# A change to a kernel

A Trainium2 kernel in Tile for eight cores. Each change is traced through the code before it is run; then its result is given, and at the end why.

## The inputs

From the reference program:

~~~python
kernel_name = 'mk_flamingo_gated_d2_seqx_r8_33f818'
~~~

The reference program's inputs, by name, type and shape, before any split over the cores:

~~~text
x: bfloat16 [64, 64, 128]
ctx_1024: bfloat16 [64, 64, 128]
g_xattn: bfloat16 [2]
g_ffn: bfloat16 [2]
L0_xattn_Wg: bfloat16 [128, 8]
L0_xattn_bg: bfloat16 [8]
L0_xattn_W1: bfloat16 [8, 128, 512]
L0_xattn_b1: bfloat16 [8, 512]
L0_xattn_W2: bfloat16 [8, 512, 128]
L0_xattn_b2: bfloat16 [8, 128]
L0_ffn_gate_w: bfloat16 [32, 128]
L0_ffn_gate_bias: bfloat16 [32]
L0_ffn_w_gate: bfloat16 [32, 64, 128]
L0_ffn_w_up: bfloat16 [32, 64, 128]
L0_ffn_w_down: bfloat16 [32, 128, 64]
L0_ffn_sh_gate: bfloat16 [128, 128]
L0_ffn_sh_up: bfloat16 [128, 128]
L0_ffn_sh_down: bfloat16 [128, 128]
L1_xattn_W_Q: bfloat16 [128, 128]
L1_xattn_b_Q: bfloat16 [128]
L1_xattn_W_K: bfloat16 [128, 128]
L1_xattn_b_K: bfloat16 [128]
L1_xattn_W_V: bfloat16 [128, 128]
L1_xattn_b_V: bfloat16 [128]
L1_xattn_W_O: bfloat16 [128, 128]
L1_xattn_b_O: bfloat16 [128]
L1_ffn_W1: bfloat16 [512, 128]
L1_ffn_b1: bfloat16 [512]
L1_ffn_W2: bfloat16 [128, 512]
L1_ffn_b2: bfloat16 [128]
~~~

## The kernel

This version passes the check below.

~~~python
import contextlib
import concourse.bass as bass
import concourse.tile as tile
from concourse import mybir
from concourse.masks import make_identity
from concourse.kernels.custom_comms.mesh import tile_mesh_allgather_device
BF = mybir.dt.bfloat16
HF = mybir.dt.float16
F32 = mybir.dt.float32
ALU = mybir.AluOpType
ACT = mybir.ActivationFunctionType
AX = mybir.AxisListType
GROUPS = [list(range(8))]
BIG = 3.0e38
NH = 2
TH = 2
HT = 256
NB = 4
def input_shard_spec():
    ax = ("core_a", "core_b", "hbm")
    return {"x": (ax, None, None), "ctx_1024": (ax, None, None)}
def kernel(tc, ins, outs):
    nc = tc.nc
    ins = {k: v[tuple(slice(None) for _ in v.shape)] for k, v in ins.items()}
    out = outs[0][:, :, :]
    with contextlib.ExitStack() as st:
        cst = st.enter_context(tc.sbuf_pool(name="cst", bufs=1))
        wk = st.enter_context(tc.sbuf_pool(name="wk", bufs=2))
        pbig = st.enter_context(tc.psum_pool(name="pbig", bufs=5))
        psm = st.enter_context(tc.psum_pool(name="psm", bufs=1))
        pya = st.enter_context(tc.psum_pool(name="pya", bufs=2))
        def big():
            return pbig.tile([128, 512], F32, name="big", tag="big")
        def bigt(dt=F32):
            return pbig.tile([128, 512 if dt == F32 else 1024], dt, name="bigt", tag="big")
        def sm(dt=F32):
            return psm.tile([128, 512 if dt == F32 else 1024], dt, name="sm", tag="sm")
        def yacc():
            y = pya.tile([128, 512], F32, name="yacc", tag="yacc")
            return y[:, 0:HT].rearrange("p (t d) -> p t d", d=128)
        def yt():
            return pya.tile([128, 1024], HF, name="yt", tag="yacc")
        def c(shape, dt, name):
            return cst.tile(shape, dt, name=name, tag=name)
        def w(shape, dt, name, bufs=None):
            return wk.tile(shape, dt, name=name, tag=name, bufs=bufs)
        V, S, G, PE, SP = nc.vector, nc.scalar, nc.gpsimd, nc.tensor, nc.sync
        man = contextlib.ExitStack()
        man.enter_context(tc.manual_schedule(engines={mybir.EngineType.Pool}))
        ctx_s = c([128, NH, TH, 128], BF, "ctx_s")
        SP.dma_start(out=ctx_s[:], in_=ins["ctx_1024"].rearrange("b s d -> (b s) d").rearrange("(h p t) d -> p h t d", h=NH, t=TH))
        x_s = c([128, NH, TH, 128], BF, "x_s")
        SP.dma_start(out=x_s[:], in_=ins["x"].rearrange("b s d -> (b s) d").rearrange("(h p t) d -> p h t d", h=NH, t=TH))
        wg_s = c([128, 8], BF, "wg_s")
        S.dma_start(out=wg_s[:], in_=ins["L0_xattn_Wg"])
        brow = c([1, 4, 128], BF, "brow")
        S.dma_start(out=brow[0:1, 0, 0:8], in_=ins["L0_xattn_bg"].unsqueeze(0))
        w1 = c([128, 8, 512], BF, "w1")
        w1p = c([128, 8, 512], HF, "w1p")
        for g in range(4):
            SP.dma_start(out=w1[:, 2 * g:2 * g + 2, :], in_=ins["L0_xattn_W1"][2 * g:2 * g + 2].rearrange("e d f -> d e f"))
        G.dma_start(out=w1p[127:128, :, :], in_=ins["L0_xattn_b1"].unsqueeze(0))
        kx = c([128, NH * NB, 16, 64], HF, "kx")
        vb = c([128, 32, 3, 2, 8], HF, "vb")
        oneb = c([128, 3, 2, 8], HF, "oneb")
        sel = c([16, 16, 64], HF, "sel")
        onesrow = c([1, 128], BF, "onesrow")
        V.memset(onesrow[:], 1.0)
        dummy = c([128, 2], F32, "dummy")
        V.memset(dummy[:], 0.0)
        S.activation(out=dummy[:, 1:2], in_=dummy[:, 0:1], func=ACT.Exp)
        ident = c([128, 128], BF, "ident")
        make_identity(nc, ident[:])
        tm = c([128, 128], BF, "tm")
        G.affine_select(out=tm[:], in_=ident[:], compare_op=ALU.not_equal, fill=-1.0, base=-127, pattern=[[0, 128]], channel_multiplier=1)
        identh = c([128, 128], HF, "identh")
        make_identity(nc, identh[:])
        mhalf = c([128, TH], F32, "mhalf")
        V.memset(mhalf[:], -0.5)
        m8b = c([128, NH * TH, 8], F32, "m8b")
        V.memset(m8b[:], BIG)
        g8b = [c([128, TH, 8], F32, "g8b%d" % h) for h in range(NH)]
        for h in range(NH):
            V.memset(g8b[h][:], BIG)
        b2r = c([128, 128], BF, "b2r")
        V.memset(b2r[:], 0.0)
        V.memset(kx[:, 0:2].rearrange("p b h k -> p (b h k)").bitcast(F32), 0.0)
        g_s = c([128, 4], BF, "g_s")
        S.dma_start(out=g_s[:, 0:2], in_=ins["g_xattn"].partition_broadcast(128))
        S.dma_start(out=g_s[:, 2:4], in_=ins["g_ffn"].partition_broadcast(128))
        w2 = c([128, 32, 128], BF, "w2")
        w2v = ins["L0_xattn_W2"].rearrange("e f d -> (e f) d").rearrange("(p c) d -> p c d", c=32)
        SP.dma_start(out=w2[:, 0:8, :], in_=w2v[:, 0:8, :])
        SP.dma_start(out=w2[:, 8:32, :], in_=w2v[:, 8:32, :])
        SP.dma_start(out=b2r[0:128:16, :], in_=ins["L0_xattn_b2"])
        gw_s = c([32, 128], BF, "gw_s")
        SP.dma_start(out=gw_s[:], in_=ins["L0_ffn_gate_w"])
        gb_s = c([128, 32], BF, "gb_s")
        SP.dma_start(out=gb_s[:], in_=ins["L0_ffn_gate_bias"].partition_broadcast(128))
        wgn = c([128, 17, 128], BF, "wgn")
        wun = c([128, 17, 128], BF, "wun")
        wdn = c([128, 2048], BF, "wdn")
        wdsn = c([128, 128], BF, "wdsn")
        SP.dma_start(out=wgn[:, 0:16, :], in_=ins["L0_ffn_w_gate"].rearrange("e i d -> (e i) d").rearrange("(p c) d -> p c d", c=16))
        SP.dma_start(out=wun[:, 0:16, :], in_=ins["L0_ffn_w_up"].rearrange("e i d -> (e i) d").rearrange("(p c) d -> p c d", c=16))
        SP.dma_start(out=wgn[:, 16, :], in_=ins["L0_ffn_sh_gate"])
        SP.dma_start(out=wun[:, 16, :], in_=ins["L0_ffn_sh_up"])
        SP.dma_start(out=wdsn[:], in_=ins["L0_ffn_sh_down"])
        SP.dma_start(out=wdn[:].rearrange("p (e i) -> p e i", i=64), in_=ins["L0_ffn_w_down"].rearrange("e h i -> h e i"))
        wqkvo = c([128, 4, 128], BF, "wqkvo")
        for i, n in enumerate(("W_K", "W_V", "W_Q", "W_O")):
            SP.dma_start(out=wqkvo[:, i, :], in_=ins["L1_xattn_" + n])
        cols = c([128, 8], BF, "cols")
        SP.dma_start(out=brow[0:1, 3, :], in_=ins["L1_xattn_b_V"].unsqueeze(0))
        for i, n in enumerate(("b_K", "b_Q")):
            SP.dma_start(out=cols[:, i:i + 1], in_=ins["L1_xattn_" + n].unsqueeze(1))
        SP.dma_start(out=cols[:, 4:8], in_=ins["L1_ffn_b1"].rearrange("(p c) -> p c", c=4))
        f1n = c([128, 512], BF, "f1n")
        SP.dma_start(out=f1n[:], in_=ins["L1_ffn_W1"].rearrange("(p c) d -> p (c d)", c=4))
        f2n = c([128, 512], BF, "f2n")
        SP.dma_start(out=f2n[:], in_=ins["L1_ffn_W2"])
        SP.dma_start(out=brow[0:1, 1, :], in_=ins["L1_xattn_b_O"].unsqueeze(0))
        SP.dma_start(out=brow[0:1, 2, :], in_=ins["L1_ffn_b2"].unsqueeze(0))
        def transposes(dst, srcs, evac, get=None):
            dt = srcs[0].dtype
            idt = ident if dt == BF else identh
            p = (get or sm)(dt)
            pv = p[:].rearrange("p (n m) -> p n m", m=128)
            k, m = srcs[0].shape
            for i, s in enumerate(srcs):
                PE.transpose(out=pv[0:m, i, 0:k], in_=s, identity=idt[0:k, 0:k])
            evac(dst, pv[0:m, 0:len(srcs), 0:k])
        ev_dve = lambda o, i: V.tensor_copy(out=o, in_=i)
        ev_act = lambda o, i: S.copy(out=o, in_=i)
        ctxT = c([128, NH, TH, 128], BF, "ctxT")
        transposes(ctxT[:].rearrange("p h t m -> p (h t) m"), [ctx_s[:, h, t, :] for h in range(NH) for t in range(TH)], ev_dve)
        NT = NH * TH
        lgp = sm()
        lgv = lgp[:, 0:NT * 8].rearrange("p (t e) -> p t e", e=8)
        for t in range(NT):
            PE.matmul(out=lgv[:, t, :], lhsT=ctxT[:, t // TH, t % TH, :], rhs=wg_s[:], start=True, stop=False)
            PE.matmul(out=lgv[:, t, :], lhsT=onesrow[:], rhs=brow[0:1, 0, 0:8], start=False, stop=True)
        lg = c([128, NT, 8], F32, "lg")
        V.tensor_copy(out=lg[:], in_=lgv)
        m8 = c([128, NT, 8], F32, "m8")
        for t in range(NT):
            V.max(out=m8[:, t, :], in_=lg[:, t, :])
        ex = c([128, NT, 8], F32, "ex")
        V.tensor_tensor(out=ex[:], in0=lg[:], in1=m8[:, :, 0:1].broadcast_to([128, NT, 8]), op=ALU.subtract)
        S.activation(out=ex[:], in_=ex[:], func=ACT.Exp)
        V.tensor_copy(out=m8b[:, :, 0:2], in_=m8[:, :, 0:2])
        lgr = c([128, NT, 8], F32, "lgr")
        for t in range(NT):
            V.match_replace(out=lgr[:, t, :], in_to_replace=m8b[:, t, :], in_values=lg[:, t, :], imm_value=-BIG)
        msk = c([128, NT, 8], F32, "msk")
        V.tensor_tensor(out=msk[:], in0=lg[:], in1=lgr[:], op=ALU.not_equal)
        V.tensor_tensor(out=msk[:], in0=msk[:], in1=ex[:], op=ALU.mult)
        s1 = c([128, NT], F32, "s1")
        V.tensor_reduce(out=s1[:], in_=msk[:], axis=AX.X, op=ALU.add)
        V.reciprocal(out=s1[:], in_=s1[:])
        V.tensor_tensor(out=msk[:], in0=msk[:], in1=s1[:].unsqueeze(2).broadcast_to([128, NT, 8]), op=ALU.mult)
        c1r = c([128, NT, 8, 16], HF, "c1r")
        V.tensor_copy(out=c1r[:].rearrange("p t e r -> p (t e) r"), in_=msk[:].rearrange("p t e -> p (t e)").unsqueeze(2).broadcast_to([128, NT * 8, 16]))
        cb1 = c([128, NT, 128], HF, "cb1")
        transposes(cb1[:], [c1r[:, t, :, :].rearrange("p e r -> p (e r)") for t in range(NT)], ev_dve)
        tg = c([128, 4], F32, "tg")
        S.activation(out=tg[:], in_=g_s[:], func=ACT.Tanh)
        def layernorm(src, nm, one=False, act=False):
            stt = w([128, TH, 6], F32, "bnst")
            mv = w([128, TH, 2], F32, "bnmv")
            for t in range(TH):
                V.bn_stats(out=stt[:, t, :], in_=src[:, t, :])
            for t in range(TH):
                V.bn_aggr(out=mv[:, t, :], in_=stt[:, t, :])
            rs = w([128, TH], F32, "bnrs")
            G.tensor_scalar(out=rs[:], in0=mv[:, :, 1], scalar1=1e-5, scalar2=None, op0=ALU.add)
            G.tensor_tensor(out=rs[:], in0=rs[:], in1=mhalf[:], op=ALU.pow)
            xh = w([128, TH, 128], HF, "xh")
            for t in range(TH):
                V.tensor_scalar(out=xh[:, t, :], in0=src[:, t, :], scalar1=mv[:, t, 0:1], scalar2=rs[:, t:t + 1], op0=ALU.subtract, op1=ALU.mult)
            if one:
                V.memset(xh[:, :, 127:128], 1.0)
            xT = w([128, TH, 128], HF, "xT" + nm)
            transposes(xT[:], [xh[:, t, :] for t in range(TH)], ev_act if act else ev_dve, bigt if one else None)
            return xT[:].rearrange("p t m -> p (t m)")
        x1T = [layernorm(x_s[:, h, :, :], "1", one=True) for h in range(NH)]
        for e in range(8):
            p = big()
            PE.matmul(out=p[:], lhsT=tm[:], rhs=w1[:, e, :], start=True, stop=True)
            (ev_dve if e % 4 == 3 else ev_act)(w1p[0:127, e, :], p[0:127, :])
        G.memset(kx[:, 2:8].rearrange("p b h k -> p (b h k)").bitcast(F32), 0.0)
        G.memset(vb[:].rearrange("p a e h d -> p (a e h d)").bitcast(F32), 0.0)
        G.memset(oneb[:], 0.0)
        G.memset(oneb[0:64, 0:3:2, 0, :], 1.0)
        G.memset(oneb[64:128, 0:3:2, 1, :], 1.0)
        G.tensor_copy(out=sel[:], in_=identh[0:16, 0:16].unsqueeze(2).broadcast_to([16, 16, 64]))
        w1f = w1p[:].rearrange("p e f -> p (e f)")
        x1 = c([128, NH, TH, 128], F32, "x1")
        def moe1(h):
            yv = yacc()
            for t in range(TH):
                PE.matmul(out=yv[:, t, :], lhsT=cb1[:, h * TH + t, :], rhs=b2r[:], start=(t == 0), stop=False, skip_group_check=True)
            cb = cb1[:, h * TH:(h + 1) * TH, :].rearrange("p t m -> p (t m)").unsqueeze(1).broadcast_to([128, 2, HT])
            pend = []
            def second():
                q, hs = pend.pop(0)
                for f in range(2):
                    for t in range(TH):
                        PE.matmul(out=yv[:, t, :], lhsT=hs[:, f, t * 128:(t + 1) * 128], rhs=w2[:, 2 * q + f, :], start=False,
                                  stop=(q == 15 and f == 1), skip_group_check=True)
            for q in range(16):
                hp = big()
                hv = hp[:].rearrange("p (f t) -> p f t", f=2)
                for f in range(2):
                    PE.matmul(out=hv[:, f, :], lhsT=w1f[:, 2 * q + f::32], rhs=x1T[h], start=True, stop=True)
                hs = w([128, 2, HT], HF, "hs", 6)
                if q % 5 in (0, 2):
                    V.scalar_tensor_tensor(out=hs[:], in0=hv, scalar=0.0, in1=cb, op0=ALU.max, op1=ALU.mult)
                else:
                    hr = w([128, 2, HT], HF, "hr", 4)
                    S.activation(out=hr[:], in_=hv, func=ACT.Relu)
                    V.tensor_tensor(out=hs[:], in0=hr[:], in1=cb, op=ALU.mult)
                pend.append((q, hs))
                if len(pend) > 2:
                    second()
                yield
            while pend:
                second()
            V.scalar_tensor_tensor(out=x1[:, h, :, :], in0=yv, scalar=tg[:, 0:1], in1=x_s[:, h, :, :], op0=ALU.mult, op1=ALU.add)
        x2 = c([128, NH, TH, 128], F32, "x2")
        gwT = c([128, 32], BF, "gwT")
        wgT = c([128, 17, 128], BF, "wgT")
        wuT = c([128, 17, 128], BF, "wuT")
        wdT = c([128, 17, 128], BF, "wdT")
        def prep2():
            transposes(gwT[:].unsqueeze(1), [gw_s[:]], ev_act, bigt)
            yield
            k = 0
            for g0, g1 in ((0, 8), (8, 16), (16, 17)):
                for wn, wT in ((wgn, wgT), (wun, wuT), (wdn, wdT)):
                    if wn is wdn:
                        src = [wdsn[:]] if g0 == 16 else [wdn[:, i::16] for i in range(g0, g1)]
                    else:
                        src = [wn[:, i, :] for i in range(g0, g1)]
                    transposes(wT[:, g0:g1, :], src, ev_dve if k % 2 else ev_act, bigt)
                    k += 1
                    yield
        def gate2(h):
            xT = layernorm(x1[:, h, :, :], "2")
            lp = sm()
            lv = lp[:, 0:TH * 32].rearrange("p (t e) -> p t e", e=32)
            for t in range(TH):
                PE.matmul(out=lv[:, t, :], lhsT=xT[:, t * 128:(t + 1) * 128], rhs=gwT[:], start=True, stop=True)
            sc = w([128, TH, 32], F32, "sc")
            S.activation(out=sc[:], in_=lv, func=ACT.Tanh, scale=0.5)
            V.tensor_scalar(out=sc[:], in0=sc[:], scalar1=0.5, scalar2=0.5, op0=ALU.mult, op1=ALU.add)
            sb = w([128, TH, 32], F32, "sb")
            V.tensor_tensor(out=sb[:], in0=sc[:], in1=gb_s[:].unsqueeze(1).broadcast_to([128, TH, 32]), op=ALU.add)
            sv = sb[:].rearrange("p t (g a b) -> p (t g) a b", a=2, b=2)
            NG = TH * 8
            mx = w([128, NG, 2], F32, "mx")
            mn = w([128, NG, 2], F32, "mn")
            V.tensor_tensor(out=mx[:], in0=sv[:, :, :, 0], in1=sv[:, :, :, 1], op=ALU.max)
            V.tensor_tensor(out=mn[:], in0=sv[:, :, :, 0], in1=sv[:, :, :, 1], op=ALU.min)
            t1 = w([128, NG], F32, "t1")
            t2 = w([128, NG], F32, "t2")
            t3 = w([128, NG], F32, "t3")
            gs = w([128, TH, 8], F32, "gs")
            V.tensor_tensor(out=t1[:], in0=mx[:, :, 0], in1=mx[:, :, 1], op=ALU.max)
            V.tensor_tensor(out=t2[:], in0=mx[:, :, 0], in1=mx[:, :, 1], op=ALU.min)
            V.tensor_tensor(out=t3[:], in0=mn[:, :, 0], in1=mn[:, :, 1], op=ALU.max)
            V.tensor_tensor(out=t2[:], in0=t2[:], in1=t3[:], op=ALU.max)
            V.tensor_tensor(out=gs[:].rearrange("p t g -> p (t g)"), in0=t1[:], in1=t2[:], op=ALU.add)
            g8 = w([128, TH, 8], F32, "g8")
            gr = w([128, TH, 8], F32, "gr")
            for t in range(TH):
                V.max(out=g8[:, t, :], in_=gs[:, t, :])
            V.tensor_copy(out=g8b[h][:, :, 0:4], in_=g8[:, :, 0:4])
            for t in range(TH):
                V.match_replace(out=gr[:, t, :], in_to_replace=g8b[h][:, t, :], in_values=gs[:, t, :], imm_value=-BIG)
            V.tensor_tensor(out=gr[:], in0=gr[:], in1=gs[:], op=ALU.not_equal)
            mk = w([128, TH, 32], F32, "mk")
            V.tensor_tensor(out=mk[:].rearrange("p t (g a) -> p (t g) a", a=4), in0=sb[:].rearrange("p t (g a) -> p (t g) a", a=4),
                            in1=gr[:].rearrange("p t g -> p (t g)").unsqueeze(2).broadcast_to([128, NG, 4]), op=ALU.mult)
            e8 = w([128, TH, 8], F32, "e8")
            er = w([128, TH, 32], F32, "er")
            for t in range(TH):
                V.max(out=e8[:, t, :], in_=mk[:, t, :])
            for t in range(TH):
                V.match_replace(out=er[:, t, :], in_to_replace=e8[:, t, :], in_values=mk[:, t, :], imm_value=-BIG)
            V.tensor_tensor(out=er[:], in0=er[:], in1=mk[:], op=ALU.not_equal)
            V.tensor_tensor(out=er[:], in0=er[:], in1=sc[:], op=ALU.mult)
            s2 = w([128, TH], F32, "s2")
            V.tensor_reduce(out=s2[:], in_=er[:], axis=AX.X, op=ALU.add)
            V.tensor_scalar(out=s2[:], in0=s2[:], scalar1=1e-20, scalar2=0.4, op0=ALU.add, op1=ALU.mult)
            V.reciprocal(out=s2[:], in_=s2[:])
            V.tensor_tensor(out=er[:], in0=er[:], in1=s2[:].unsqueeze(2).broadcast_to([128, TH, 32]), op=ALU.mult)
            c2r = w([128, TH, 32, 4], HF, "c2r")
            V.tensor_copy(out=c2r[:].rearrange("p t e r -> p (t e) r"), in_=er[:].rearrange("p t e -> p (t e)").unsqueeze(2).broadcast_to([128, TH * 32, 4]))
            cb2 = w([128, TH, 128], HF, "cb2")
            transposes(cb2[:], [c2r[:, t, :, :].rearrange("p e r -> p (e r)") for t in range(TH)], ev_dve)
            return xT, cb2[:].rearrange("p t m -> p (t m)").unsqueeze(1).broadcast_to([128, 2, HT])
        def moe2(h, xT, cb2):
            yv = yacc()
            order = [(i, i + 2) for i in range(0, 16, 2)] + [(16, 17)]
            pend = []
            def second():
                oi, c0, n, aw = pend.pop(0)
                for k in range(n):
                    for t in range(TH):
                        PE.matmul(out=yv[:, t, :], lhsT=aw[:, k, t * 128:(t + 1) * 128], rhs=wdT[:, c0 + k, :],
                                  start=(oi == 0 and k == 0 and t == 0), stop=(oi == 8), skip_group_check=True)
            for oi, (c0, c1_) in enumerate(order):
                n = c1_ - c0
                guv = [big()[:].rearrange("p (k t) -> p k t", k=2) for _ in range(2)]
                for i, wT in enumerate((wgT, wuT)):
                    for k in range(n):
                        PE.matmul(out=guv[i][:, k, :], lhsT=wT[:, c0 + k, :], rhs=xT, start=True, stop=True)
                sg = w([128, 2, HT], HF, "sg", 4)
                S.activation(out=sg[:, 0:n, :], in_=guv[0][:, 0:n, :], func=ACT.Silu)
                aw = w([128, 2, HT], HF, "aw", 4)
                if c0 == 16:
                    V.tensor_tensor(out=aw[:, 0:n, :], in0=guv[1][:, 0:n, :], in1=sg[:, 0:n, :], op=ALU.mult)
                else:
                    av = w([128, 2, HT], HF, "av", 4)
                    if oi % 2 == 0:
                        uh = w([128, 2, HT], HF, "uh", 3)
                        S.copy(out=uh[:], in_=guv[1])
                        V.tensor_tensor(out=av[:], in0=uh[:], in1=cb2, op=ALU.mult)
                        V.tensor_tensor(out=aw[:], in0=av[:], in1=sg[:], op=ALU.mult)
                    else:
                        V.tensor_tensor(out=av[:], in0=guv[1], in1=cb2, op=ALU.mult)
                        V.tensor_tensor(out=aw[:], in0=av[:], in1=sg[:], op=ALU.mult)
                pend.append((oi, c0, n, aw))
                if len(pend) > 1:
                    second()
                yield
            while pend:
                second()
            V.scalar_tensor_tensor(out=x2[:, h, :, :], in0=yv, scalar=tg[:, 2:3], in1=x1[:, h, :, :], op0=ALU.mult, op1=ALU.add)
        kT = c([128, NH * NB, TH, 32], HF, "kT")
        def prep3():
            kp = big()
            PE.matmul(out=kp[:], lhsT=wqkvo[:, 0, :], rhs=ctxT[:].rearrange("p h t m -> p (h t m)"), start=True, stop=True)
            kv = kp[:].rearrange("p (h t b j) -> p h t b j", h=NH, t=TH, b=NB)
            for h in range(NH):
                S.activation(out=kT[:, h * NB:(h + 1) * NB, :, :].rearrange("p b t j -> p t b j"), in_=kv[:, h], func=ACT.Identity, bias=cols[:, 0:1])
            for hd in range(16):
                SP.dma_start(out=kx[8 * hd:8 * hd + 8, :, hd, :], in_=kT[8 * hd:8 * hd + 8, :, :, :].rearrange("p b t j -> p b (t j)"))
            yield
            cdup = c([128, 8, 2, TH, 32], BF, "cdup")
            for h in range(NH):
                for t in range(TH):
                    G.tensor_copy(out=cdup[:, h * NB:(h + 1) * NB, :, t, :],
                                  in_=ctxT[:, h, t, :].rearrange("p (b j) -> p b j", j=32).unsqueeze(2).broadcast_to([128, NB, 2, 32]))
            for b4 in range(2):
                vp = big()
                PE.matmul(out=vp[:], lhsT=onesrow[:], rhs=brow[0:1, 3, :].unsqueeze(1).broadcast_to([1, 4, 128]), start=True, stop=False, skip_group_check=True)
                for b in range(4):
                    bb = b4 * 4 + b
                    PE.matmul(out=vp[:, b * 128:(b + 1) * 128], lhsT=cdup[:, bb].rearrange("p a t j -> p (a t j)"), rhs=wqkvo[:, 1, :],
                              start=False, stop=(b == 3), skip_group_check=True)
                vv = vp[:].rearrange("p (bj e h d) -> p bj e h d", bj=16, e=2, h=2)
                for hh in range(2):
                    S.copy(out=vb[64 * hh:64 * hh + 64, b4 * 16:(b4 + 1) * 16, 0:3:2, hh, :], in_=vv[64 * hh:64 * hh + 64, :, :, hh, :])
                yield
        x3 = c([128, NH, TH, 128], F32, "x3")
        def attn_q(h):
            xT = layernorm(x2[:, h, :, :], "3", act=(h == 1))
            qp = sm()
            PE.matmul(out=qp[:, 0:HT], lhsT=wqkvo[:, 2, :], rhs=xT, start=True, stop=True)
            qT = w([128, NB, TH, 32], HF, "qT")
            S.activation(out=qT[:].rearrange("p b t j -> p t b j"), in_=qp[:, 0:HT].rearrange("p (t b j) -> p t b j", t=TH, b=NB),
                         func=ACT.Identity, bias=cols[:, 1:2])
            qv = qT[:].rearrange("p b t j -> p b (t j)")
            nT = w([16, 2, 128], HF, "nT")
            for bp in range(2):
                nm = w([128, 16], HF, "nm")
                for g in range(2):
                    sp = big()
                    for b in range(2):
                        bb = h * NB + bp * 2 + b
                        PE.matmul(out=sp[64 * b:64 * b + 64, :], lhsT=qv[:, bp * 2 + b, :], rhs=kx[:, bb, g * 8:(g + 1) * 8, :].rearrange("p h k -> p (h k)"),
                                  start=True, stop=True, skip_group_check=True, tile_position=(0, 64 * b))
                    V.tensor_reduce(out=nm[:, g * 8:(g + 1) * 8], in_=sp[:].rearrange("p (h k) -> p h k", k=64), axis=AX.X, op=ALU.max, negate=True)
                transposes(nT[:, bp:bp + 1, :], [nm[:]], ev_dve)
            return qv, nT
        def attn_s(h, qv, nT):
            cs = pya.tile([128, 512], F32, name="yacc", tag="yacc")
            cv = cs[:].rearrange("p (s b q) -> p s b q", s=2, b=NB)
            pts = []
            for b in range(NB):
                bb = h * NB + b
                sp = big()
                spv = sp[:].rearrange("p (j q) -> p j q", j=8)
                for j in range(8):
                    PE.matmul(out=spv[:, j, :], lhsT=kx[:, bb, 2 * j:2 * j + 2, :].rearrange("p h k -> p (h k)"), rhs=qv[:, b, :],
                              start=(j == 0), stop=False, skip_group_check=True)
                for j in range(8):
                    PE.matmul(out=spv[:, j, :], lhsT=sel[:, 2 * j:2 * j + 2, :].rearrange("p h k -> p (h k)"),
                              rhs=nT[:, b // 2, 64 * (b % 2):64 * (b % 2) + 64], start=False, stop=True, skip_group_check=True)
                pT = w([128, 8, 64], HF, "pT", 5)
                S.activation(out=pT[:], in_=spv, func=ACT.Exp, scale=float(8.0 ** -0.5))
                pts.append(pT)
            for b in range(NB):
                bb = h * NB + b
                for s_ in range(2):
                    for e in range(2):
                        for jj in range(4):
                            lw = vb[:, bb * 4 + jj, e:e + 2] if s_ == 0 else oneb[:, e:e + 2]
                            PE.matmul(out=cv[32 * jj:32 * jj + 32, s_, b, :], lhsT=lw.rearrange("p e h d -> p (e h d)"), rhs=pts[b][:, 2 * jj + e, :],
                                      start=(b == 0 and s_ == 0 and e == 0), stop=(e == 1), skip_group_check=True, tile_position=(0, 32 * jj))
            rc = w([128, HT], F32, "rc")
            V.reciprocal(out=rc[:], in_=cs[:, HT:2 * HT])
            cT = w([128, TH, NB, 32], HF, "cT")
            V.tensor_tensor(out=cT[:].rearrange("p t b j -> p b t j"), in0=cv[:, 0].rearrange("p b (t j) -> p b t j", t=TH),
                            in1=rc[:].rearrange("p (b t j) -> p b t j", b=NB, t=TH), op=ALU.mult)
            ov = sm()
            o2 = ov[:, 0:HT].rearrange("p (t d) -> p t d", t=TH)
            for t in range(TH):
                PE.matmul(out=o2[:, t, :], lhsT=cT[:, t].rearrange("p b j -> p (b j)"), rhs=wqkvo[:, 3, :], start=True, stop=False, skip_group_check=True)
                PE.matmul(out=o2[:, t, :], lhsT=onesrow[:], rhs=brow[0:1, 1, :], start=False, stop=True, skip_group_check=True)
            V.scalar_tensor_tensor(out=x3[:, h, :, :], in0=o2, scalar=tg[:, 1:2], in1=x2[:, h, :, :], op0=ALU.mult, op1=ALU.add)
        f1T = c([128, 4, 128], BF, "f1T")
        f2T = c([128, 4, 128], BF, "f2T")
        def prep4():
            ones_f = c([128, 128], F32, "ones_f")
            V.memset(ones_f[:], 1.0 / 65536.0)
            asum = c([128, 2], F32, "asum")
            for i, src in enumerate((f1n, f2n)):
                ab = w([128, 512], BF, "neg")
                S.activation(out=ab[:], in_=src[:], func=ACT.Abs, accum_out=asum[:, i:i + 1])
            scp = big()
            PE.matmul(out=scp[:, 0:2], lhsT=ones_f[:], rhs=asum[:], start=True, stop=True)
            thr = c([128, 4], F32, "thr")
            V.tensor_scalar(out=thr[:, 0:2], in0=scp[:, 0:2], scalar1=1e-8, scalar2=0.5, op0=ALU.max, op1=ALU.mult)
            V.tensor_scalar(out=thr[:, 2:4], in0=scp[:, 0:2], scalar1=1e-8, scalar2=-0.5, op0=ALU.max, op1=ALU.mult)
            for i, (src, dst) in enumerate(((f1n, f1T), (f2n, f2T))):
                neg = w([128, 512], BF, "neg")
                V.tensor_scalar(out=neg[:], in0=src[:], scalar1=thr[:, 2 + i:3 + i], scalar2=None, op0=ALU.is_lt)
                ft = w([128, 512], BF, "ft")
                V.scalar_tensor_tensor(out=ft[:], in0=src[:], scalar=thr[:, i:i + 1], in1=neg[:], op0=ALU.is_gt, op1=ALU.subtract)
                srcs = [ft[:, k * 128:(k + 1) * 128] for k in range(4)] if i == 0 else [ft[:, k::4] for k in range(4)]
                transposes(dst[:], srcs, ev_act, bigt)
                yield
        mine = [c([128, TH, 128], BF, "mine%d" % h) for h in range(NH)]
        every = [c([128, 8, TH * 128], BF, "every%d" % h) for h in range(NH)]
        of = out.rearrange("b s d -> (b s) d").rearrange("(r h p t) d -> h r p t d", r=8, h=NH, t=TH)
        def ffn(h):
            xT = layernorm(x3[:, h, :, :], "4", act=(h == 1))
            gh = w([128, 4, HT], HF, "gh")
            for f in range(4):
                hp = big()
                PE.matmul(out=hp[:, 0:HT], lhsT=f1T[:, f, :], rhs=xT, start=True, stop=True)
                S.activation(out=gh[:, f, :], in_=hp[:, 0:HT], func=ACT.Gelu, bias=cols[:, 4 + f:5 + f])
            ov = yacc()
            for t in range(TH):
                PE.matmul(out=ov[:, t, :], lhsT=onesrow[:], rhs=brow[0:1, 2, :], start=True, stop=False, skip_group_check=True)
                for f in range(4):
                    PE.matmul(out=ov[:, t, :], lhsT=gh[:, f, t * 128:(t + 1) * 128], rhs=f2T[:, f, :], start=False, stop=(f == 3), skip_group_check=True)
            V.scalar_tensor_tensor(out=mine[h][:], in0=ov, scalar=tg[:, 3:4], in1=x3[:, h, :, :], op0=ALU.mult, op1=ALU.add)
        def send(h):
            tile_mesh_allgather_device(tc, every[h][:], mine[h][:].rearrange("p t d -> p (t d)"), "R p f -> S p R f", replica_groups=GROUPS)
            for r in range(8):
                (nc.sync if r % 2 else nc.scalar).dma_start(out=of[h, r], in_=every[h][:, r, :].rearrange("p (t d) -> p t d", t=TH))
        def aux():
            yield from prep2()
            yield from prep3()
        def step(g, n=1):
            for _ in range(n):
                if next(g, "end") == "end":
                    return False
            return True
        ax = aux()
        m = moe1(0)
        q = 0
        while step(m):
            q += 1
            if q >= 8 and q % 2 == 0:
                step(ax)
        ga = gate2(0)
        m = moe1(1)
        q = 0
        while step(m):
            q += 1
            step(ax)
        while step(ax):
            pass
        gb = gate2(1)
        a4 = prep4()
        m = moe2(0, *ga)
        while step(m):
            step(a4)
        qa = attn_q(0)
        for _ in moe2(1, *gb):
            pass
        qb = attn_q(1)
        attn_s(0, *qa)
        attn_s(1, *qb)
        ffn(0)
        ffn(1)
        man.close()
        send(0)
        send(1)
~~~

## The check

Each version is built for the chip and then run in the instruction-level simulator with its race detector on. The run must end, and the outputs must be finite and agree with the reference within bounds. A version can fail by a data race, a semaphore race, a deadlock, NaN or inf, wrong values, a read of memory that it has not written, or a refusal by the build. The simulator fills memory that was never written with NaN and refuses most reads of bytes that still belong to an earlier tile. Tile gives a tile its slot at its first write; tiles of one tag take their slots in the order in which the code first writes them, while other ready work may be reordered; a deadlock over slots is found when the kernel is built.

## Change 1, to the kernel above

~~~diff
--- before.py
+++ after.py
@@ -60,12 +60,22 @@
         for g in range(4):
             SP.dma_start(out=w1[:, 2 * g:2 * g + 2, :], in_=ins["L0_xattn_W1"][2 * g:2 * g + 2].rearrange("e d f -> d e f"))
         G.dma_start(out=w1p[127:128, :, :], in_=ins["L0_xattn_b1"].unsqueeze(0))
-        kx = c([128, NH * NB, 16, 64], HF, "kx")
+        kx = c([128, NH * NB, 2, 2, 64], HF, "kx")
         vb = c([128, 32, 3, 2, 8], HF, "vb")
         oneb = c([128, 3, 2, 8], HF, "oneb")
-        sel = c([16, 16, 64], HF, "sel")
+        selc = c([128, 2, 2], F32, "selc")
+        msc = c([128, 4], F32, "msc")
+        wke = c([128, 2, 4, 2, 16], BF, "wke")
+        wqe = c([128, 2, 4, 2, 16], BF, "wqe")
+        bke = c([1, 2, 4, 2, 16], BF, "bke")
+        bqe = c([1, 2, 4, 2, 16], BF, "bqe")
+        nmx = [c([128, 2, 4, 32], HF, "nmx%d" % h) for h in range(NH)]
+        onesl = c([1, 512], BF, "onesl")
         onesrow = c([1, 128], BF, "onesrow")
         V.memset(onesrow[:], 1.0)
+        V.memset(onesl[:], 1.0)
+        V.memset(bke[:], 0.0)
+        V.memset(bqe[:], 0.0)
         dummy = c([128, 2], F32, "dummy")
         V.memset(dummy[:], 0.0)
         S.activation(out=dummy[:, 1:2], in_=dummy[:, 0:1], func=ACT.Exp)
@@ -84,7 +94,6 @@
             V.memset(g8b[h][:], BIG)
         b2r = c([128, 128], BF, "b2r")
         V.memset(b2r[:], 0.0)
-        V.memset(kx[:, 0:2].rearrange("p b h k -> p (b h k)").bitcast(F32), 0.0)
         g_s = c([128, 4], BF, "g_s")
         S.dma_start(out=g_s[:, 0:2], in_=ins["g_xattn"].partition_broadcast(128))
         S.dma_start(out=g_s[:, 2:4], in_=ins["g_ffn"].partition_broadcast(128))
@@ -112,8 +121,9 @@
             SP.dma_start(out=wqkvo[:, i, :], in_=ins["L1_xattn_" + n])
         cols = c([128, 8], BF, "cols")
         SP.dma_start(out=brow[0:1, 3, :], in_=ins["L1_xattn_b_V"].unsqueeze(0))
-        for i, n in enumerate(("b_K", "b_Q")):
-            SP.dma_start(out=cols[:, i:i + 1], in_=ins["L1_xattn_" + n].unsqueeze(1))
+        for be, n in ((bke, "b_K"), (bqe, "b_Q")):
+            for e in range(2):
+                SP.dma_start(out=be[0:1, e, :, 0, :], in_=ins["L1_xattn_" + n].rearrange("(g e c) -> e g c", g=4, e=2)[e].unsqueeze(0))
         SP.dma_start(out=cols[:, 4:8], in_=ins["L1_ffn_b1"].rearrange("(p c) -> p c", c=4))
         f1n = c([128, 512], BF, "f1n")
         SP.dma_start(out=f1n[:], in_=ins["L1_ffn_W1"].rearrange("(p c) d -> p (c d)", c=4))
@@ -187,13 +197,18 @@
         for e in range(8):
             p = big()
             PE.matmul(out=p[:], lhsT=tm[:], rhs=w1[:, e, :], start=True, stop=True)
-            (ev_dve if e % 4 == 3 else ev_act)(w1p[0:127, e, :], p[0:127, :])
-        G.memset(kx[:, 2:8].rearrange("p b h k -> p (b h k)").bitcast(F32), 0.0)
+            ev_act(w1p[0:127, e, :], p[0:127, :])
+        G.memset(wke[:], 0.0)
+        G.memset(wqe[:], 0.0)
+        for h in range(NH):
+            G.memset(nmx[h][:], 0.0)
+        G.tensor_tensor(out=selc[:].rearrange("p e h -> p (e h)"), in0=ident[:, 16:20], in1=ident[:, 52:56], op=ALU.add)
+        G.tensor_tensor(out=selc[:].rearrange("p e h -> p (e h)"), in0=selc[:].rearrange("p e h -> p (e h)"), in1=ident[:, 88:92], op=ALU.add)
+        G.tensor_tensor(out=selc[:].rearrange("p e h -> p (e h)"), in0=selc[:].rearrange("p e h -> p (e h)"), in1=ident[:, 124:128], op=ALU.add)
         G.memset(vb[:].rearrange("p a e h d -> p (a e h d)").bitcast(F32), 0.0)
         G.memset(oneb[:], 0.0)
         G.memset(oneb[0:64, 0:3:2, 0, :], 1.0)
         G.memset(oneb[64:128, 0:3:2, 1, :], 1.0)
-        G.tensor_copy(out=sel[:], in_=identh[0:16, 0:16].unsqueeze(2).broadcast_to([16, 16, 64]))
         w1f = w1p[:].rearrange("p e f -> p (e f)")
         x1 = c([128, NH, TH, 128], F32, "x1")
         def moe1(h):
@@ -338,16 +353,20 @@
             while pend:
                 second()
             V.scalar_tensor_tensor(out=x2[:, h, :, :], in0=yv, scalar=tg[:, 2:3], in1=x1[:, h, :, :], op0=ALU.mult, op1=ALU.add)
-        kT = c([128, NH * NB, TH, 32], HF, "kT")
         def prep3():
-            kp = big()
-            PE.matmul(out=kp[:], lhsT=wqkvo[:, 0, :], rhs=ctxT[:].rearrange("p h t m -> p (h t m)"), start=True, stop=True)
-            kv = kp[:].rearrange("p (h t b j) -> p h t b j", h=NH, t=TH, b=NB)
-            for h in range(NH):
-                S.activation(out=kT[:, h * NB:(h + 1) * NB, :, :].rearrange("p b t j -> p t b j"), in_=kv[:, h], func=ACT.Identity, bias=cols[:, 0:1])
-            for hd in range(16):
-                SP.dma_start(out=kx[8 * hd:8 * hd + 8, :, hd, :], in_=kT[8 * hd:8 * hd + 8, :, :, :].rearrange("p b t j -> p b (t j)"))
-            yield
+            V.tensor_reduce(out=msc[:], in_=ident[:].rearrange("p (g x d) -> p x g d", x=4, d=8), axis=AX.XY, op=ALU.add)
+            for wt, i in ((wke, 0), (wqe, 2)):
+                G.tensor_copy(out=wt[:, :, :, 0, :], in_=wqkvo[:, i, :].rearrange("p (g e c) -> p e g c", g=4, e=2))
+            for e in range(2):
+                kp = big()
+                PE.matmul(out=kp[:], lhsT=wke[:, e].rearrange("p g z c -> p (g z c)"), rhs=ctxT[:].rearrange("p h t m -> p (h t m)"), start=True, stop=False)
+                PE.matmul(out=kp[:], lhsT=bke[0:1, e].rearrange("p g z c -> p (g z c)"), rhs=onesl[:], start=False, stop=True)
+                kv = kp[:].rearrange("p (h t b j) -> p h b t j", h=NH, t=TH, b=NB)
+                for h in range(NH):
+                    for i in range(2):
+                        S.activation(out=kx[:, h * NB:(h + 1) * NB, e, i, :].rearrange("p b (t j) -> p b t j", t=TH), in_=kv[:, h],
+                                     func=ACT.Identity, scale=msc[:, i:i + 1], bias=selc[:, e, i:i + 1])
+                yield
             cdup = c([128, 8, 2, TH, 32], BF, "cdup")
             for h in range(NH):
                 for t in range(TH):
@@ -367,49 +386,55 @@
         x3 = c([128, NH, TH, 128], F32, "x3")
         def attn_q(h):
             xT = layernorm(x2[:, h, :, :], "3", act=(h == 1))
-            qp = sm()
-            PE.matmul(out=qp[:, 0:HT], lhsT=wqkvo[:, 2, :], rhs=xT, start=True, stop=True)
-            qT = w([128, NB, TH, 32], HF, "qT")
-            S.activation(out=qT[:].rearrange("p b t j -> p t b j"), in_=qp[:, 0:HT].rearrange("p (t b j) -> p t b j", t=TH, b=NB),
-                         func=ACT.Identity, bias=cols[:, 1:2])
-            qv = qT[:].rearrange("p b t j -> p b (t j)")
-            nT = w([16, 2, 128], HF, "nT")
-            for bp in range(2):
-                nm = w([128, 16], HF, "nm")
-                for g in range(2):
-                    sp = big()
-                    for b in range(2):
-                        bb = h * NB + bp * 2 + b
-                        PE.matmul(out=sp[64 * b:64 * b + 64, :], lhsT=qv[:, bp * 2 + b, :], rhs=kx[:, bb, g * 8:(g + 1) * 8, :].rearrange("p h k -> p (h k)"),
-                                  start=True, stop=True, skip_group_check=True, tile_position=(0, 64 * b))
-                    V.tensor_reduce(out=nm[:, g * 8:(g + 1) * 8], in_=sp[:].rearrange("p (h k) -> p h k", k=64), axis=AX.X, op=ALU.max, negate=True)
-                transposes(nT[:, bp:bp + 1, :], [nm[:]], ev_dve)
-            return qv, nT
-        def attn_s(h, qv, nT):
+            qps = pya.tile([128, 512], F32, name="yacc", tag="yacc")
+            qpv = qps[:].rearrange("p (e m) -> p e m", e=2)
+            xb = xT.rearrange("p (t b j) -> p b t j", t=TH, b=NB)
+            for e in range(2):
+                PE.matmul(out=qpv[:, e, :], lhsT=wqe[:, e].rearrange("p g z c -> p (g z c)"), rhs=xb, start=(e == 0), stop=False, skip_group_check=True)
+                PE.matmul(out=qpv[:, e, :], lhsT=bqe[0:1, e].rearrange("p g z c -> p (g z c)"), rhs=onesl[:, 0:HT], start=False, stop=True, skip_group_check=True)
+            q0 = w([128, 2, NB, 64], HF, "q0")
+            S.copy(out=q0[:].rearrange("p e b q -> p (e b q)"), in_=qps[:])
+            sps = [big() for g in range(4)]
+            nm = w([128, 2, 4, 4], HF, "nm")
+            for e in range(2):
+                for b in range(NB):
+                    for g in range(4):
+                        PE.matmul(out=sps[g][64 * (b % 2):64 * (b % 2) + 64, (2 * (b // 2) + e) * 128:(2 * (b // 2) + e + 1) * 128],
+                                  lhsT=q0[32 * g:32 * g + 32, e, b, :], rhs=kx[32 * g:32 * g + 32, h * NB + b, e].rearrange("p i k -> p (i k)"),
+                                  start=True, stop=True, skip_group_check=True, tile_position=(32 * g, 64 * (b % 2)))
+            for g in range(4):
+                V.tensor_reduce(out=nm[:, :, g, :], in_=sps[g][:].rearrange("p (a x k) -> p a x k", a=2, k=64), axis=AX.X, op=ALU.max, negate=True)
+            V.tensor_copy(out=nmx[h][:, :, :, 16:32], in_=nm[:].rearrange("p a g x -> p a (g x)").unsqueeze(2).broadcast_to([128, 2, 4, 16]))
+            for e in range(2):
+                for bp in range(2):
+                    PE.matmul(out=qpv[:, e, bp * 128:(bp + 1) * 128], lhsT=nmx[h][:, bp].rearrange("p g x -> p (g x)"), rhs=identh[:],
+                              start=False, stop=True, skip_group_check=True)
+            qx = w([128, 2, NB, 64], HF, "qx")
+            V.tensor_copy(out=qx[:].rearrange("p e b q -> p (e b q)"), in_=qps[:])
+            return qx
+        def attn_s(h, qx):
+            sps = [big() for g in range(4)]
+            for e in range(2):
+                for b in range(NB):
+                    for g in range(4):
+                        PE.matmul(out=sps[g][:, (e * NB + b) * 64:(e * NB + b + 1) * 64], lhsT=kx[32 * g:32 * g + 32, h * NB + b, e].rearrange("p i k -> p (i k)"),
+                                  rhs=qx[32 * g:32 * g + 32, e, b, :], start=True, stop=True, skip_group_check=True, tile_position=(32 * g, 0))
+            pts = []
+            for g in range(4):
+                pT = w([128, 2, NB, 64], HF, "pT", 5)
+                S.activation(out=pT[:].rearrange("p e b q -> p (e b q)"), in_=sps[g][:], func=ACT.Exp, scale=float(8.0 ** -0.5))
+                pts.append(pT)
             cs = pya.tile([128, 512], F32, name="yacc", tag="yacc")
             cv = cs[:].rearrange("p (s b q) -> p s b q", s=2, b=NB)
-            pts = []
+            for e in range(2):
+                for g in range(4):
+                    PE.matmul(out=cs[32 * g:32 * g + 32, HT:2 * HT], lhsT=oneb[:, e:e + 2].rearrange("p e h d -> p (e h d)"),
+                              rhs=pts[g][:, e].rearrange("p b q -> p (b q)"), start=(e == 0), stop=(e == 1), skip_group_check=True, tile_position=(0, 32 * g))
             for b in range(NB):
-                bb = h * NB + b
-                sp = big()
-                spv = sp[:].rearrange("p (j q) -> p j q", j=8)
-                for j in range(8):
-                    PE.matmul(out=spv[:, j, :], lhsT=kx[:, bb, 2 * j:2 * j + 2, :].rearrange("p h k -> p (h k)"), rhs=qv[:, b, :],
-                              start=(j == 0), stop=False, skip_group_check=True)
-                for j in range(8):
-                    PE.matmul(out=spv[:, j, :], lhsT=sel[:, 2 * j:2 * j + 2, :].rearrange("p h k -> p (h k)"),
-                              rhs=nT[:, b // 2, 64 * (b % 2):64 * (b % 2) + 64], start=False, stop=True, skip_group_check=True)
-                pT = w([128, 8, 64], HF, "pT", 5)
-                S.activation(out=pT[:], in_=spv, func=ACT.Exp, scale=float(8.0 ** -0.5))
-                pts.append(pT)
-            for b in range(NB):
-                bb = h * NB + b
-                for s_ in range(2):
-                    for e in range(2):
-                        for jj in range(4):
-                            lw = vb[:, bb * 4 + jj, e:e + 2] if s_ == 0 else oneb[:, e:e + 2]
-                            PE.matmul(out=cv[32 * jj:32 * jj + 32, s_, b, :], lhsT=lw.rearrange("p e h d -> p (e h d)"), rhs=pts[b][:, 2 * jj + e, :],
-                                      start=(b == 0 and s_ == 0 and e == 0), stop=(e == 1), skip_group_check=True, tile_position=(0, 32 * jj))
+                for e in range(2):
+                    for g in range(4):
+                        PE.matmul(out=cv[32 * g:32 * g + 32, 0, b, :], lhsT=vb[:, (h * NB + b) * 4 + g, e:e + 2].rearrange("p e h d -> p (e h d)"),
+                                  rhs=pts[g][:, e, b, :], start=False, stop=(e == 1), skip_group_check=True, tile_position=(0, 32 * g))
             rc = w([128, HT], F32, "rc")
             V.reciprocal(out=rc[:], in_=cs[:, HT:2 * HT])
             cT = w([128, TH, NB, 32], HF, "cT")
@@ -418,8 +443,8 @@
             ov = sm()
             o2 = ov[:, 0:HT].rearrange("p (t d) -> p t d", t=TH)
             for t in range(TH):
-                PE.matmul(out=o2[:, t, :], lhsT=cT[:, t].rearrange("p b j -> p (b j)"), rhs=wqkvo[:, 3, :], start=True, stop=False, skip_group_check=True)
-                PE.matmul(out=o2[:, t, :], lhsT=onesrow[:], rhs=brow[0:1, 1, :], start=False, stop=True, skip_group_check=True)
+                PE.matmul(out=o2[:, t, :], lhsT=onesrow[:], rhs=brow[0:1, 1, :], start=True, stop=False, skip_group_check=True)
+                PE.matmul(out=o2[:, t, :], lhsT=cT[:, t].rearrange("p b j -> p (b j)"), rhs=wqkvo[:, 3, :], start=False, stop=True, skip_group_check=True)
             V.scalar_tensor_tensor(out=x3[:, h, :, :], in0=o2, scalar=tg[:, 1:2], in1=x2[:, h, :, :], op0=ALU.mult, op1=ALU.add)
         f1T = c([128, 4, 128], BF, "f1T")
         f2T = c([128, 4, 128], BF, "f2T")
@@ -436,10 +461,12 @@
             V.tensor_scalar(out=thr[:, 0:2], in0=scp[:, 0:2], scalar1=1e-8, scalar2=0.5, op0=ALU.max, op1=ALU.mult)
             V.tensor_scalar(out=thr[:, 2:4], in0=scp[:, 0:2], scalar1=1e-8, scalar2=-0.5, op0=ALU.max, op1=ALU.mult)
             for i, (src, dst) in enumerate(((f1n, f1T), (f2n, f2T))):
+                bc = lambda k: thr[:, k:k + 1].broadcast_to([128, 512])
                 neg = w([128, 512], BF, "neg")
-                V.tensor_scalar(out=neg[:], in0=src[:], scalar1=thr[:, 2 + i:3 + i], scalar2=None, op0=ALU.is_lt)
+                G.tensor_tensor(out=neg[:], in0=src[:], in1=bc(2 + i), op=ALU.is_lt)
                 ft = w([128, 512], BF, "ft")
-                V.scalar_tensor_tensor(out=ft[:], in0=src[:], scalar=thr[:, i:i + 1], in1=neg[:], op0=ALU.is_gt, op1=ALU.subtract)
+                G.tensor_tensor(out=ft[:], in0=src[:], in1=bc(i), op=ALU.is_gt)
+                G.tensor_tensor(out=ft[:], in0=ft[:], in1=neg[:], op=ALU.subtract)
                 srcs = [ft[:, k * 128:(k + 1) * 128] for k in range(4)] if i == 0 else [ft[:, k::4] for k in range(4)]
                 transposes(dst[:], srcs, ev_act, bigt)
                 yield
@@ -495,8 +522,8 @@
         for _ in moe2(1, *gb):
             pass
         qb = attn_q(1)
-        attn_s(0, *qa)
-        attn_s(1, *qb)
+        attn_s(0, qa)
+        attn_s(1, qb)
         ffn(0)
         ffn(1)
         man.close()
~~~

### Trace

1. The hunks in order.
- Setup: `kx` becomes `[128, 8, 2, 2, 64]`; `sel` goes. New are `selc`, `msc`, `wke`, `wqe`, `bke`, `bqe`, `nmx0/1`, `onesl`, with VectorE memsets; the `kx` zeroing goes.
- Bias loads: b_K and b_Q go into `bke`/`bqe` instead of `cols[:, 0:2]`.
- `w1p` evacuation is all ScalarE; GpSimd memsets `wke`, `wqe`, `nmx` and builds `selc` from `ident`.
- `prep3`: `msc`, padded weights, K written by ScalarE into `kx`; `kT` and its DMAs go.
- `attn_q`/`attn_s`: a `yacc`-tag `qps`, four `big` tiles per phase, row tiles.
- `ov`: bias matmul first. `prep4`: compares on GpSimd. Calls pass `qa`, `qb` unsplit.

2. Who writes the new constants? `bke` and `bqe` get a full memset, then DMAs of `rearrange("(g e c) -> e g c")[e].unsqueeze(0)`, shape [1,4,16], into `be[0:1, e, :, 0, :]`, also [1,4,16]. `wke`/`wqe` are zeroed, then `wt[:, :, :, 0, :]` [128,2,4,16] takes the same shape from `wqkvo`. `cols` columns 0 and 1 are now never written, but only `cols[:, 4 + f:5 + f]` is read.

3. Layout of K. Channel 32g+16e+c goes to `wke[:, e, g, 0, c]`, so the matmul for e puts it on partition 32g+c, c below 16; rows 32g+16 to 32g+31 are zero. `msc[p, x]` sums `ident` over g and d, giving 1 where (p mod 32)//8 = x. So `scale=msc[:, i:i + 1]` keeps head i's eight channels. Head is 4g+2e+i. Over h, e and i the activation writes all 8·2·2·64 elements of `kx`, so the removed memset leaves no hole. Scale and bias are [128,1] F32 pointers, which the Trainium skill (ScalarE: Activation LUTs) allows.

4. Do the selector rows match? `ident[:, 16:20]` sets rows 16..19, `52:56` rows 52..55 (32+20), `88:92` rows 64+24.., `124:128` rows 96+28... Thus `selc` is 1 at row 32g+16+4g+2e+i. `nm` is [a, g, x] with a = b//2, x = 2e+i, because the score columns start at `(2 * (b // 2) + e) * 128` followed by i·64+k. First: b=0,e=0 → 0; middle: b=2,e=0 → 256; last: b=3,e=1 → 384 to 511 on partitions 64..127. `nmx[..., 16:32]` holds (g x) in every group, so row 32g+16+4g+x receives the negated max for that head. The indices agree.

5. Do selector rows pollute the max pass? `q0` rows 16..31 of each group come from zero weights and zero bias, so `selc` meets 0. The max is of clean scores.

6. `qps` accumulation. e=0 starts with `start=(e == 0)`, clearing the bank; e=1 finds clear bits and overwrites columns 256..511; both bias matmuls add. `S.copy` reads all 512 columns, then four matmuls with `start=False` add `nmx` transposed by `identh` over each (e, bp) block of 128 columns. Does `stop=True` before them spoil that? The Trainium skill (PSUM) says the last flag has no effect and a synchronised mid-sum read is allowed. Bits are set, so they add. Rows below 16 of each group get 0 from the `nmx` memset. `qx` reads afterwards, ordered by Tile. Reads and writes of `qps` by ScalarE, VectorE and TensorE are tracked on one tile.

7. Row tiles and banks. `tile_position=(32 * g, 64 * (b % 2))` agrees with operands starting at 32g and output at 64·(b%2). The danger is different row tiles in one bank; here row tile g writes only `sps[g]`, four separate `big` tiles, and two live tiles never share a bank. In `attn_s` position (32g, 0) with 32×128 weights again writes only `sps[g]`. Each block has `start=True` and no later addition, so clearing bits costs nothing. The partition starts 0/32/64/96 are legal by the TensorE page. All columns are written: `(e * NB + b) * 64` runs 0 to 448.

8. `cs`. e=0 of the sums starts each quadrant g, clearing that quadrant only; e=1 adds. Value matmuls have `start=False`: their e=0 overwrites on clear bits, e=1 adds. Could a value matmul pass the start of its quadrant? The byte ranges differ, so the order rests on Tile's bank tracking, which keeps queue order for two TensorE instructions in one bank. The sums precede in the code and need the same `pts[g]`. `vb` index (h·NB+b)·4+g with partitions i·64+k matches `vv`'s (bj e h d), head 4g+2e+h. `pT` rows are (i k), so contraction fits.

9. The `ov` swap: t=1's bias with `start=True` no longer depends on `cT`. If it overtook t=0's `cT` matmul, its start would clear t=0's bits and that matmul would overwrite the bias. The order written is bias0, cT0, bias1, cT1. Bank-level tracking with queue order for TensorE pairs holds it on one tile. In code order the group is right. This is a residual risk only if that order is not kept.

10. Slots. `big` has 5: `attn_q` holds 4 until its reductions, needing no further `big`; `attn_s` holds 4 until the Exps. `pT` has 5 slots: head half 1's second tile waits on half 0's matmuls, which need nothing of `attn_s(1)`. `yacc` has 2: moe2(0) releases before `qps`(0), which may live across the first writes of moe2(1)'s `yv`; moe2(1) releases before `qps`(1), whose inputs come from `x2`; each `cs` follows. `qx` has 2 slots for 2 tiles. `sm` is one slot: ov(0) may now take it early, but only after attn_q(1)'s layernorm tile, and nothing between needs `sm`. No cycle.

11. GpSimd in program order. The new copies wait on `wqkvo` DMAs; `prep4` compares wait on `thr`, which comes from ScalarE sums and `scp`, issued earlier. None waits on a later GpSimd operation. All operands are SBUF: `thr`, `src`, `neg`, `ft`, `ident`, `selc`. Mixed bf16/F32 inputs and `is_lt`/`is_gt` on GpSimd: the Trainium skill does not say they are barred; compute is fp32 on the ordinary elementwise path. Results are (src>t) − (src<−t), as before, exact in bf16.

12. Build checks. The fp16 reduction is a max, not a sum; `msc` sums into F32. The largest APs carry three free dims (`xb`: b, t, j; `kv[:, h]`). `kx` drops from 16 KiB to 4 KiB per partition and `kT` is gone; the additions are a few KiB, so space is not at issue.

13. Weighing: no certain fault emerged. The riskiest new access is the late accumulation into `qps` after the `q0` read, closed by `start=(e == 0)` followed only by `start=False`; next are the row tiles, closed by one `sps[g]` per g. Remaining doubt lies in the `ov` order of step 9 and in GpSimd compare legality. The forecast is that the version passes.

Verdict before the run: it passes the check (chance of passing: 83 in 100).

### Result

The version was refused by the build.

~~~text
AssertionError: tensor_tensor on nc.gpsimd: is_lt with in0 dt.bfloat16, in1 dt.float32 and out dt.bfloat16 has no Pool-engine datapath: with a floating-point out the Pool engine runs only pow, or add, subtract and mult on floating-point inputs (neuron-cc: NCC_IBIR766 "the Pool engine only supports pow/add/subtract/mult for float TensorTensor", or NCC_IXCG966 / NCC_IXCG083 when in0 is a 32- or 64-bit integer); use nc.vector.tensor_tensor
~~~

## Trying a fix

The message refuses a GpSimd `tensor_tensor` with `is_lt`, bf16 in0, float32 in1 and bf16 out. That is the line of `prep4` that writes `neg`: `src` is `f1n` or `f2n`, both `BF`; `bc(2 + i)` broadcasts a column of `thr`, which is `F32`; `neg` is `BF`. With a floating-point output a `tensor_tensor` on the Pool engine runs only pow, or add, subtract and mult on floating-point inputs. Change 1 moved this compare from VectorE. The next compare, `is_gt` into `ft`, has the same dtypes and the same slip. A repair can put both compares on an engine whose `tensor_tensor` has them; the message names `nc.vector.tensor_tensor`. The subtraction `ft - neg` is a permitted float operation and can stay on GpSimd, as can the adds that build `selc`, so only the two compares move.

~~~diff
--- before.py
+++ after.py
@@ -464,7 +464,7 @@
                 bc = lambda k: thr[:, k:k + 1].broadcast_to([128, 512])
                 neg = w([128, 512], BF, "neg")
-                G.tensor_tensor(out=neg[:], in0=src[:], in1=bc(2 + i), op=ALU.is_lt)
+                V.tensor_tensor(out=neg[:], in0=src[:], in1=bc(2 + i), op=ALU.is_lt)
                 ft = w([128, 512], BF, "ft")
-                G.tensor_tensor(out=ft[:], in0=src[:], in1=bc(i), op=ALU.is_gt)
+                V.tensor_tensor(out=ft[:], in0=src[:], in1=bc(i), op=ALU.is_gt)
                 G.tensor_tensor(out=ft[:], in0=ft[:], in1=neg[:], op=ALU.subtract)
                 srcs = [ft[:, k * 128:(k + 1) * 128] for k in range(4)] if i == 0 else [ft[:, k::4] for k in range(4)]
~~~

Both compares reach VectorE with the same operands and yield 0 or 1, exact in bf16; the GpSimd subtraction gives -1, 0 or 1 and waits for them through Tile. No tile is added and no slot count changes. The refusal came while the kernel was built, so the new row-tiled attention has not yet been run. A fault hidden there, such as the order of matmuls in one bank, is the main risk. Chance of passing: 80 in 100.

The patched version passed the check.

The run confirms that the build accepts both compares on VectorE and that the patched version, which was not run on a chip, meets the bounds. The patch cures the fault and adds no order beyond the data's own. It gives up the part of the change that moved the compares to GpSimd; the subtraction stays there. Neither compare was tested alone: the build named `is_lt`, and the printed rule covers `is_gt`. No other printed line shows the slip.

## Why change 1 failed

The deciding rule comes from the build's message: on the Pool engine a `tensor_tensor` with a floating-point output is accepted or refused by its operation, and fp32 elementwise compute does not add a compare to the list. Before the change both compares stood on VectorE, as `V.tensor_scalar` and `V.scalar_tensor_tensor`, where this limit does not apply.

On a chip. The build refuses this version, so no program exists and nothing reaches a chip.

The trace in hindsight. Step 11 went wrong. It reached the right lines, then took fp32 elementwise compute as enough to make `is_lt` and `is_gt` legal on GpSimd, without a source that allows them. The code offered a warning but no proof: apart from the two compares, the `tensor_tensor` operations on GpSimd are `pow` in `layernorm`, the new `add`s for `selc` and the new `subtract` in `prep4`, while every compare given to an arithmetic instruction before the change stood on VectorE. The `not_equal` in `G.affine_select` is another instruction and vouches for nothing here. Step 13 named this legality as remaining doubt yet still forecast a pass at 83.

Step 12 miscounted the access patterns. `xb` and `kv[:, h]` do have three free dims, but the new memsets of `wke[:]`, `wqe[:]`, `bke[:]` and `bqe[:]` are written with four. The patched version keeps them and passes, so the step's conclusion stands. It also keeps the `ov` order doubted in step 9.

To carry over. When a change moves a `tensor_tensor` to GpSimd with a floating-point output, check the `op` itself: by the message only `pow`, or `add`, `subtract` and `mult` on floating-point inputs, are accepted, so a `tensor_tensor` compare such as `is_lt` or `is_gt` belongs on VectorE.
